# A change to a kernel

A Trainium2 kernel in raw Bass for eight cores. Each change is traced through the code before it is run; then its result is given, and at the end why.

## The inputs

The reference program's inputs, by name, type and shape, before any split over the cores:

~~~text
x: float32 [8, 128, 256]
ctx_2048: float32 [8, 128, 256]
mask_1xSxS2_ff0: float32 [1, 128, 128]
L0_xattn_Wq: float32 [256, 2048]
L0_xattn_bq: float32 [2048]
L0_xattn_Wk: float32 [256, 512]
L0_xattn_bk: float32 [512]
L0_xattn_Wv: float32 [256, 512]
L0_xattn_bv: float32 [512]
L0_xattn_Wo: float32 [2048, 256]
L0_xattn_qn_w: float32 [128]
L0_xattn_kn_w: float32 [128]
L0_ffn_gate_weight: float32 [32, 256]
L0_ffn_gate_up_proj: float32 [32, 192, 256]
L0_ffn_down_proj: float32 [32, 256, 96]
L1_xattn_wq: float32 [256, 256]
L1_xattn_bq: float32 [256]
L1_xattn_wkv: float32 [512, 256]
L1_xattn_bkv: float32 [512]
L1_xattn_wp: float32 [256, 256]
L1_xattn_bp: float32 [256]
L1_ffn_gate_w: float32 [1024, 256]
L1_ffn_gate_b: float32 [1024]
L1_ffn_val_w: float32 [1024, 256]
L1_ffn_val_b: float32 [1024]
L1_ffn_out_w: float32 [256, 1024]
L1_ffn_out_b: float32 [256]
~~~

## The kernel

This version passes the check below. Parts that the changes do not touch are left out, as marked.

~~~python
from contextlib import ExitStack
import concourse.bass as bass
from concourse import mybir
P = 128
BANK = 512
F32 = mybir.dt.float32
F32R = mybir.dt.float32r
BF16 = mybir.dt.bfloat16
ALU = mybir.AluOpType
ACT = mybir.ActivationFunctionType
AX_X = mybir.AxisListType.X
CORES = 8
B, S, D = 8, 128, 256
KC = D // P
NH0, NKV0, HD0 = 16, 4, 128
GH = NH0 // NKV0
NE, TOPK, INTER = 32, 8, 96
# ... lines 18 to 20 left out
GW = EG * INTER
GT = GW // P
NH1 = 16
HD1 = D // NH1
HC = P // HD1
HB = 4
VW = HD1 + 1
LAST1 = D - HB * HD1
HIDDEN = 4 * D
HALF = HIDDEN // 2
QUARTER = HIDDEN // 4
POOLS = 208
QUADRANT = 32
HP = QUADRANT // HD1
HT = HIDDEN // P
RND = 12582912.0
LN_EPS, RMS_EPS = 1e-5, 1e-6
WGU = 2 * KC * GW
WDN = GT * D
WM = WGU + WDN
LEAD = 4
# ... lines 42 to 48 stand in the diff
    (0, D), (D, D), (2 * D, HIDDEN), (2 * D + HIDDEN, HIDDEN), (2 * D + 2 * HIDDEN, D)))
ROWS = 3 * D + 2 * HIDDEN
K_MADE, K_SQ, K_SUMS, K_NORM, K_SCALED, K_TURNED, K_KEPT = range(1, 8)
SIGNALS = """
x_in ctx_in cols_in mask_in bk_in wk_in wv_in gate_in wkv1_in wqp_in bias1_in wf_in0 wf_in1 wf_in2 out_stored
ident ones bk_zeroed head_mask powers key_scale
# ... lines 55 to 59 left out
k1_made k1_kept v1_made v1_kept v1_ready pair_mask keys1
wqp_scale wqp_ready wqp_turned wqp_kept wp_split units_zeroed
wsum gamma_made gamma_ready wf_raw wf_clipped wf_ready
x3_scale x3_ready x3_turned x3_kept q1_made q1_kept0 q1_kept1 s1 s1_max s1_exp p1_turned p1_kept0 p1_kept1
pv1 o1_made o1_by_127 o_ready o_turned o1_kept out1 x2_biased x3_added
# ... lines 65 to 68 left out
def build(nc, io, out):
    with ExitStack() as ctx:
        room = ctx
        def sb(name, shape, dt=F32):
            return room.enter_context(nc.sbuf_tensor(name, shape, dt))
        psum = ctx.enter_context(nc.psum_tensor("psum", [P, 8 * BANK], F32))
        bank = [psum[:, i * BANK:(i + 1) * BANK] for i in range(8)]
# ... lines 76 to 81 left out
        cols = sb("cols", [P, COLS])
        mask = sb("mask", [P, S])
        gate_t = sb("gate_t", [P, KC, NE])
        wkv1 = sb("wkv1", [P, KC, 2 * D])
        wqp = sb("wqp", [P, 2 * KC, D])
# ... lines 87 to 89 left out
        ident = sb("ident", [P, P])
        ones = sb("ones", [P, P])
# ... lines 92 to 99 left out
        w_scale = sb("w_scale", [P, 2 * KC])
# ... lines 101 to 143 left out
        share = sb("share", [P, TOPK])
        cum = sb("cum", [P, TOPK])
        kept = sb("kept", [P, TOPK])
        left = sb("left", [P, TOPK])
# ... lines 148 to 154 stand in the diff
        amax = sb("amax", [P, 4])
        scale = sb("scale", [P, 4])
        inv = sb("inv", [P, 4])
        low = sb("low", [P, 4])
        whole = sb("whole", [P, D])
        centred = sb("centred", [P, D])
        nmax1 = sb("nmax1", [P, NH1])
        rinv1 = sb("rinv1", [P, NH1])
# ... lines 163 to 169 left out
        v1b = sb("v1b", [P, NH1, VW])
# ... lines 171 to 185 left out
        wdl = sb("wdl", [P, WDN], F32R)
        wgh = sb("wgh", [P, 2, WGU], F32R)
        wgl = sb("wgl", [P, 2, WGU], F32R)
        hh = sb("hh", [P, 2, GW], F32R)
# ... lines 190 to 197 stand in the diff
        wp_hi = sb("wp_hi", [P, KC, D], F32R)
        wp_lo = sb("wp_lo", [P, KC, D], F32R)
        o1_127 = sb("o1_127", [P, D])
        attention1.close()
        room = ctx
        units = sb("units", [P, 3 * QUADRANT])
        units_t = sb("units_t", [3 * QUADRANT, P], F32R)
        gate_b = sb("gate_b", [3 * QUADRANT, HIDDEN], F32R)
# ... lines 206 to 209 left out
        hid_rnd = sb("hid_rnd", [P, HIDDEN])
        hid_t = sb("hid_t", [P, HT, S], BF16)
        y = sb("y", [P, D])
        SA, SB, TURN, QA, QB, PT, OT, ACC = 0, 7, 2, 4, 5, 6, 3, 1
        q_bank = (bank[QA], bank[QB])
        s_bank = (bank[SA], bank[SB])
        gu_bank = ((bank[3], bank[4]), (bank[5], bank[6]), (bank[7], bank[0]))
        p1_bank = (bank[0], bank[3])
        q1_bank = (bank[3], bank[0])
        s1_bank = (bank[4], bank[5], bank[6], bank[7])
        H_BANK = (0, 4, 5, 3)
        turned_quarter = lambda i: by_head(bank[H_BANK[i]][:, 0:QUARTER], QUARTER // P)
        turned_place = lambda i: hid_t[:, i * HT // 4:(i + 1) * HT // 4, :]
        LATE = 6
        block = ctx.enter_context(nc.Block())
        def wait_kept(engine, g):
            if g in SPLIT_DOWN:
                engine.wait_ge(s["h_split"], SPLIT_DOWN.index(g) + 1)
            else:
                engine.wait_ge(s["h_kept"], WHOLE_DOWN.index(g) + 1)
        def turned_bank(g):
            return bank[0] if g >= LEAD and g % 2 == 0 else bank[TURN]
        def down_place(g):
            if g < LEAD:
                return wdh[:, :], wdl[:, :]
            i, half = divmod(g - LEAD, 2)
            at = slice(half * WDN, (half + 1) * WDN)
            return wgh[:, i, at], wgl[:, i, at]
        by_head = lambda a, n: a.rearrange("p (h e) -> p h e", h=n)
        spread = lambda a, n: a.rearrange("p (h o) -> p h o", o=1).broadcast_to([P, a.shape[1], n])
        heads = lambda g: slice(g * GH, (g + 1) * GH)
        @block.sync
        def _(sp):
            sp.dma_start(x[:, :], io["x"]).then_inc(s["x_in"], 16)
            sp.dma_start(wkv0[:, 0], io["wk0"]).then_inc(s["wk_in"], 16)
            for g in range(NKV0):
                sp.dma_start(wq[:, g], io["wq"][g]).then_inc(wq_in[g], 16)
                if g == 0:
                    sp.dma_start(cols[:, :], io["cols"]).then_inc(s["cols_in"], 16)
# ... lines 249 to 253 left out
            sp.dma_start(wkv1[:, :, :], io["wkv1"]).then_inc(s["wkv1_in"], 16)
            sp.dma_start(gate_t[:, :, :], io["gate_t"]).then_inc(s["gate_in"], 16)
            sp.dma_start(wqp[:, :, :], io["wqp"]).then_inc(s["wqp_in"], 16)
# ... lines 257 to 266 left out
        def _(pe):
            def turn(to, src, n, signal):
                for c in range(n):
                    last = nc.tensor.transpose(to[:, c * P:(c + 1) * P], src[:, c * P:(c + 1) * P], ident[:, :])
                last.then_inc(s[signal], 1)
            def keep_clock(n, to):
                for _ in range(n):
                    nc.tensor.matmul(to[:, 0:P], ones[:, :], ones[:, :], start=True, stop=True)
            pe.wait_ge(s["ones"], 1)
            keep_clock(WARM_START, bank[QA])
            pe.wait_ge(s["ident"], 2)
# ... lines 278 to 346 left out
            def keys1():
# ... lines 348 to 387 left out
            def weight_sizes(first, end):
                pe.wait_ge(s["wsum"], end)
                nc.tensor.matmul(bank[SB][:, first:end], ones[:, :], wsum[:, first:end], start=True, stop=True).then_inc(s["gamma_made"], 1)
# ... lines 391 to 410 left out
            def gate_up(g):
# ... lines 412 to 415 left out
                if g == 1:
                    pe.wait_ge(s["v1_kept"], 1)
                    pe.wait_ge(s["wqp_kept"], 2)
                if g == 2:
                    pe.wait_ge(s["gamma_ready"], 1)
                if g >= 3:
                    pe.wait_ge(s["weighed"], g - 2)
                if g >= LEAD:
                    pe.wait_ge(s["x_lo"], 1)
                    for half in range(2):
                        pe.wait_ge(s["wgu_lo"], 2 * (g - LEAD) + half + 1)
                        for c in range(KC):
                            at = slice((half * KC + c) * GW, (half * KC + c + 1) * GW)
                            high, low = wgh[:, g % 2, at], wgl[:, g % 2, at]
                            to = gu_bank[g % 3][half][:, 0:GW]
# ... lines 431 to 435 left out
                for half in range(2):
                    for c in range(KC):
                        at = (half * KC + c) * GW
                        last = nc.tensor.matmul(gu_bank[g % 3][half][:, 0:GW], xn_t[:, 1, c, :], wm[:, g, at:at + GW],
                                                start=c == 0, stop=c == KC - 1)
                last.then_inc(s["gate_up"], 1)
            def turn_hidden(g):
# ... lines 443 to 452 left out
                turn(turned_bank(g), h0[:, g % 3], GT, "h_turned")
            def down(g):
                wait_kept(pe, g)
                to = bank[ACC][:, 0:D]
                if g not in SPLIT_DOWN:
                    for t in range(GT):
                        at = WGU + t * D
                        last = nc.tensor.matmul(to, h0_t[:, g % 2, t * P:(t + 1) * P], wm[:, g, at:at + D],
                                                start=False, stop=g == NG - 1 and t == GT - 1)
                else:
                    pe.wait_ge(s["wdn_lo"], SPLIT_DOWN.index(g) + 1)
                    place = down_place(g)
                    for t in range(GT):
                        high, low = (w[:, t * D:(t + 1) * D] for w in place)
                        h_high, h_low = (h[:, g % 2, t * P:(t + 1) * P] for h in (hh, hl))
                        nc.tensor.matmul(to, h_high, high, start=False, stop=False)
                        nc.tensor.matmul(to, h_high, low, start=False, stop=False)
                        last = nc.tensor.matmul(to, h_low, high, start=False, stop=g == NG - 1 and t == GT - 1)
# ... lines 471 to 478 left out
                down(g)
            for g in range(NG - AHEAD, NG):
                if g + 1 < NG:
                    turn_hidden(g + 1)
# ... lines 483 to 508 stand in the diff
                    pe.wait_ge(s[f"p1_kept{j % 2}"], j // 2)
                for r in range(HB):
                    last = nc.tensor.transpose(p1_bank[j % 2][:, r * S:(r + 1) * S], prob1[:, j * HB + r, :], ident[:, :])
                last.then_inc(s["p1_turned"], 1)
            def attend1(j):
                pe.wait_ge(s[f"p1_kept{j % 2}"], j // 2 + 1)
                if j == 0:
                    pe.wait_ge(s["v1_ready"], 1)
                    pe.wait_ge(s["x2_biased"], 1)
                for r in range(HB):
                    h = j * HB + r
                    to = bank[ACC][:, h * VW:(h + 1) * VW] if j < 3 else bank[LATE][:, r * VW:(r + 1) * VW]
                    last = nc.tensor.matmul(to, p1_t[:, j, r * S:(r + 1) * S],
                                            v1b[:, h, :], start=True, stop=True)
                last.then_inc(s["pv1"], 1)
            for c in range(KC):
                scores1(c)
            keep_clock(WARM_MAXIMA, bank[TURN])
            turn_probs1(0)
            keep_clock(WARM_PROBS, bank[TURN])
            turn_probs1(1)
            attend1(0)
            turn_probs1(2)
# ... lines 532 to 538 stand in the diff
            turn(bank[TURN], whole, KC, "o_turned")
            pe.wait_ge(s["o1_kept"], 1)
            pe.wait_ge(s["wp_split"], 2)
            for part in (wp_hi, wp_lo):
                for c in range(KC):
                    last = nc.tensor.matmul(bank[0][:, 0:D], o1_t[:, c, :], part[:, c, :], start=part is wp_hi and c == 0,
                                            stop=part is wp_lo and c == KC - 1)
            last.then_inc(s["out1"], 1)
            keep_clock(WARM_NORM, bank[5])
            pe.wait_ge(s["x4_ready"], 1)
            turn(bank[TURN], whole, KC, "x4_turned")
            pe.wait_ge(s["x4_kept"], 1)
            pe.wait_ge(s["wf_ready"], 2)
            for half in range(2):
                at = slice(half * HALF, (half + 1) * HALF)
                for c in range(KC):
                    last = nc.tensor.matmul(s1_bank[2 + half], x4_t[:, c, :], w_ffn[:, 1, c * HIDDEN:][:, at],
                                            start=c == 0, stop=c == KC - 1)
                    if half == 0 and c == 0:
                        pe.wait_ge(s["x4_ready"], 2)
                        nc.tensor.transpose(bank[TURN][0:3 * QUADRANT, 0:P], units[:, :], ident[:, :]).then_inc(s["x4_turned"], 1)
                last.then_inc(s["mm_val"], 1)
                for c in range(KC):
                    nc.tensor.matmul(s1_bank[half], x4_t[:, c, :], w_ffn[:, 0, c * HIDDEN:][:, at], start=c == 0, stop=False)
# ... lines 563 to 565 left out
                nc.tensor.matmul(s1_bank[half], units_t[:, :], gate_b[:, at], start=False, stop=True).then_inc(s["mm_gate"], 1)
            keep_clock(WARM_HIDDEN, bank[TURN])
            for quarter, signal, n in ((0, "h_ready0", 1), (3, "h_ready1", 1), (1, "h_ready0", 2), (2, "h_ready0", 2)):
                pe.wait_ge(s[signal], n)
                turn(bank[H_BANK[quarter]], hid_rnd[:, quarter * QUARTER:(quarter + 1) * QUARTER], QUARTER // P, "hid_turned")
            pe.wait_ge(s["wf_ready"], 3)
            for i, (quarter, signal, n) in enumerate(((0, "hid_kept1", 1), (3, "hid_kept0", 1), (1, "hid_kept1", 2), (2, "hid_kept0", 2))):
                pe.wait_ge(s[signal], n)
                for r in range(HT // 4):
                    c = quarter * HT // 4 + r
                    last = nc.tensor.matmul(bank[ACC][:, 0:D], hid_t[:, c, :], w_ffn[:, 2, c * D:(c + 1) * D],
# ... lines 577 to 579 left out
        def _(dve):
            steps = [0]
            def chained(ins):
                steps[0] += 1
                ins.then_inc(s["chain"], 1)
                dve.wait_ge(s["chain"], steps[0])
            def moments(n, src):
# ... lines 587 to 589 left out
            def variance(n):
                i = n - 1
                nc.vector.tensor_scalar(vpe[:, i:i + 1], mv[:, i, 1:2], LN_EPS, None, ALU.add).then_inc(s[f"vpe{n}"], 1)
# ... lines 593 to 596 left out
            def normed_and_quantised(n, src, i, floor):
                a = amax[:, i:i + 1]
                moments(n, src)
                nc.vector.tensor_scalar(low[:, i:i + 1], mv[:, n - 1, 1:2], LN_EPS, floor ** 2, ALU.add, ALU.mult).then_inc(s[f"vpe{n}"], 1)
                ins = nc.vector.tensor_scalar(centred[:, :], src, mv[:, n - 1, 0:1], None, ALU.subtract)
                variance(n)
                chained(ins)
                chained(nc.vector.tensor_reduce(a, centred[:, :], AX_X, ALU.max, apply_absolute_value=True))
                dve.wait_ge(s[f"rstd{n}"], 1)
                chained(nc.vector.tensor_scalar(a, a, 1.0 / 127.0, low[:, i:i + 1], ALU.mult, ALU.max))
                inverse = nc.vector.reciprocal(inv[:, i:i + 1], a)
                if n == 3:
                    dve.wait_ge(s["rstd3"], 2)
                    nc.vector.tensor_scalar(scale[:, i:i + 1], a, rstd[:, n - 1:n], None, ALU.mult).then_inc(s["x3_scale"], 1)
                chained(inverse)
                return nc.vector.tensor_scalar(whole[:, :], centred[:, :], inv[:, i:i + 1], RND, ALU.mult, ALU.add)
            nc.vector.memset(ones[:, :], 1.0).then_inc(s["ones"], 1)
# ... lines 614 to 618 left out
            dve.wait_ge(s["cols_in"], 16)
# ... lines 620 to 622 left out
            nc.vector.tensor_reduce(pair_mask[:, :], head_mask[:, :].rearrange("p (i j) -> p j i", j=HP), AX_X, ALU.add
                                    ).then_inc(s["pair_mask"], 1)
            def key_sums():
                dve.wait_ge(s["keys0"], K_SQ)
                chained(nc.vector.tensor_reduce(k_sum[:, 0, :], by_head(k_sq[:, :], NKV0), AX_X, ALU.add))
                nc.vector.tensor_scalar(k_sum[:, 1, :], k_sum[:, 0, :], HD0 * RMS_EPS, None, ALU.add).then_inc(s["keys0"], 1)
            def scale_keys():
                dve.wait_ge(s["keys0"], K_NORM)
                nc.vector.tensor_tensor(by_head(k_scaled[:, :], NKV0), by_head(bank[SA], NKV0), spread(k_norm[:, :], HD0),
                                        ALU.mult).then_inc(s["keys0"], 1)
            def keep_queries(g):
                dve.wait_ge(s["q_made"], g + 1)
                nc.vector.tensor_tensor(by_head(q_t[:, g, :], GH), by_head(q_bank[g % 2], GH),
                                        spread(cols[:, g * GH:(g + 1) * GH], S), ALU.add).then_inc(s["q_kept"], 1)
            def query_sums(g):
                dve.wait_ge(s["ssq"], g + 1)
                nc.vector.tensor_scalar(q_eps[:, heads(g)], bank[TURN][:, D + g * GH:D + (g + 1) * GH], HD0 * RMS_EPS, None,
                                        ALU.add).then_inc(s["q_eps"], 1)
            def masked_scores(g):
# ... lines 642 to 647 left out
                for r in range(GH):
                    h = g * GH + r
                    last = nc.vector.scalar_tensor_tensor(sc[:, g % 2, r * S:(r + 1) * S], s_bank[g % 2][:, r * S:(r + 1) * S],
                                                          q_norm[:, h:h + 1], mask[:, :], ALU.mult, ALU.add)
                last.then_inc(s["scores_read"], 1)
            def largest_scores(g):
                dve.wait_ge(s["scores_read"], g + 1)
                nc.vector.tensor_reduce(nmax[:, heads(g)], by_head(sc[:, g % 2], GH), AX_X, ALU.max, negate=True
# ... lines 656 to 659 left out
            def scales_of_wqp():
                dve.wait_ge(s["wqp_in"], 16)
                for j in range(2):
                    last = nc.vector.tensor_reduce(w_amax[:, j * KC:(j + 1) * KC], wqp[:, j * KC:(j + 1) * KC, :], AX_X, ALU.max,
                                                   apply_absolute_value=True)
                chained(last)
                chained(nc.vector.tensor_scalar(w_scale[:, :], w_amax[:, :], 1.0 / 127.0, 1e-8, ALU.mult, ALU.max))
                nc.vector.reciprocal(w_inv[:, :], w_scale[:, :]).then_inc(s["wqp_scale"], 1)
            def dequantised_wqp():
                dve.wait_ge(s["wqp_scale"], 1)
# ... lines 670 to 676 stand in the diff
                dve.wait_ge(s["pv"], g + 1)
                if g >= 2:
                    dve.wait_ge(s["y0"], g - 1)
                nc.vector.tensor_scalar(o_t[:, g % 2], bank[OT], cols[:, BV0][:, g:g + 1], None, ALU.add).then_inc(s["o_kept"], 1)
# ... lines 681 to 708 left out
            nc.vector.tensor_tensor(x1[:, :], x[:, :], bank[ACC][:, 0:D], ALU.add).then_inc(s["x1_added"], 1)
# ... lines 710 to 712 left out
            nc.vector.tensor_scalar(xn[:, :], x1[:, :], mv[:, 1, 0:1], None, ALU.subtract).then_inc(s["xn2"], 1)
            nc.vector.tensor_scalar(vpe[:, 1:2], mv[:, 1, 1:2], LN_EPS, None, ALU.add).then_inc(s["vpe2"], 1)
            def gammas(n, at):
                dve.wait_ge(s["gamma_made"], n)
                chained(nc.vector.tensor_scalar(gamma[:, at], bank[SB][:, at], 1.0 / (D * HIDDEN), 1e-5, ALU.mult, ALU.max))
                nc.vector.reciprocal(ginv[:, at], gamma[:, at]).then_inc(s["gamma_ready"], 1)
            def low_x():
                dve.wait_ge(s["x_hi"], 1)
                nc.vector.tensor_tensor(xl[:, :, :], xn_t[:, 1], xh[:, :, :].bitcast(F32), ALU.subtract).then_inc(s["x_lo"], 1)
            gammas(1, slice(0, 2))
# ... lines 723 to 726 left out
            nc.vector.tensor_tensor(r_max[:, :], r_max[:, :], rstd[:, 1:2], ALU.mult).then_inc(s["r_max"], 1)
# ... lines 728 to 748 left out
            def weighed_gate_times_up(g):
# ... lines 750 to 752 left out
                for e in range(EG):
                    at = slice(e * INTER, (e + 1) * INTER)
# ... lines 755 to 757 left out
            def clipped_wf(j):
                dve.wait_ge(s["wf_raw"], j + 1)
                nc.vector.tensor_scalar(wf[:, j, :], wf[:, j, :], RND + 1.0, RND - 1.0, ALU.min, ALU.max).then_inc(s["wf_clipped"], 1)
            def ternary_wf(j):
                dve.wait_ge(s["wf_clipped"], j + 1)
                nc.vector.tensor_scalar(w_ffn[:, j, :], wf[:, j, :], RND, None, ALU.subtract).then_inc(s["wf_ready"], 1)
            def low_gate_up(g, half):
                dve.wait_ge(s["wgu_hi"], 2 * (g - LEAD) + half + 1)
                at = slice(half * WGU // 2, (half + 1) * WGU // 2)
                nc.vector.tensor_tensor(wgl[:, g % 2, at], wm[:, g, at], wgh[:, g % 2, at].bitcast(F32), ALU.subtract
                                        ).then_inc(s["wgu_lo"], 1)
            def low_down(g):
                dve.wait_ge(s["wdn_hi"], SPLIT_DOWN.index(g) + 1)
                high, low = down_place(g)
                nc.vector.tensor_tensor(low, wm[:, g, WGU:], high.bitcast(F32), ALU.subtract).then_inc(s["wdn_lo"], 1)
            def low_hidden(g):
                dve.wait_ge(s["h_hi"], SPLIT_DOWN.index(g) + 1)
                nc.vector.tensor_tensor(hl[:, g % 2, :], turned_bank(g)[:, 0:GW], hh[:, g % 2, :].bitcast(F32), ALU.subtract
# ... lines 776 to 802 left out
            weighed_gate_times_up(7)
            low_down(6)
            low_hidden(6)
            clipped_wf(1)
# ... lines 807 to 822 stand in the diff
            def weighted_values(h, n, sums):
                part = sums[:, 0:n * VW].rearrange("p (h d) -> p h d", h=n)
                chained(nc.vector.reciprocal(rinv1[:, h:h + n], part[:, :, HD1]))
                nc.vector.tensor_tensor(by_head(o1[:, h * HD1:(h + n) * HD1], n), part[:, :, 0:HD1], spread(rinv1[:, h:h + n], HD1),
                                        ALU.mult).then_inc(s["o1_made"], 1)
            largest1(0)
            largest1(1)
            largest1(2)
            keep_probs1(0)
            largest1(3)
            keep_probs1(1)
            ternary_wf(1)
            chained(nc.vector.memset(o1[:, D + 1:], 127.0 * 1e-8))
            keep_probs1(3)
            dve.wait_ge(s["pv1"], 3)
            weighted_values(0, NH1 - HB, bank[ACC])
            dve.wait_ge(s["o1_made"], 1)
            chained(nc.vector.tensor_reduce(o1[:, D:D + 1], o1[:, 0:LAST1], AX_X, ALU.max, apply_absolute_value=True))
            dve.wait_ge(s["pv1"], 4)
            weighted_values(NH1 - HB, HB, bank[LATE])
            dve.wait_ge(s["o1_made"], 2)
            chained(nc.vector.tensor_reduce(amax[:, 1:2], o1[:, LAST1:], AX_X, ALU.max, apply_absolute_value=True))
            chained(nc.vector.reciprocal(inv[:, 1:2], amax[:, 1:2]))
            dve.wait_ge(s["o1_by_127"], 2)
            nc.vector.tensor_scalar(whole[:, :], o1_127[:, :], inv[:, 1:2], RND, ALU.mult, ALU.add).then_inc(s["o_ready"], 1)
            scaled = nc.vector.tensor_scalar(scale[:, 1:2], amax[:, 1:2], 1.0 / 127.0, None, ALU.mult)
# ... lines 849 to 851 left out
            nc.vector.scalar_tensor_tensor(x3[:, :], bank[0][:, 0:D], scale[:, 1:2], x2b[:, :], ALU.mult, ALU.add
                                           ).then_inc(s["x3_added"], 1)
            dve.wait_ge(s["x3_added"], 1)
            normed_and_quantised(4, x3[:, :], 2, 1e-5 / 127.0).then_inc(s["x4_ready"], 1)
            dve.wait_ge(s["rstd4"], 2)
            for j in range(2):
                last = nc.vector.scalar_tensor_tensor(unit[:, j:j + 1], amax[:, 2:3], rstd[:, 3:4], gamma[:, j:j + 1], ALU.mult, ALU.mult)
# ... lines 859 to 862 left out
            for row in range(2):
                nc.vector.tensor_copy(units[:, row * QUADRANT:row * QUADRANT + 1], unit_hi[:, :].bitcast(F32))
            nc.vector.tensor_tensor(units[:, 2 * QUADRANT:2 * QUADRANT + 1], inv_unit[:, :], unit_hi[:, :].bitcast(F32), ALU.subtract
                                    ).then_inc(s["x4_ready"], 1)
            chained(nc.vector.memset(hid[:, HIDDEN + 1:], 1e-5))
            halves = [slice(half * HALF, (half + 1) * HALF) for half in range(2)]
            for half in range(2):
                dve.wait_ge(s["mm_val"], half + 1)
                nc.vector.scalar_tensor_tensor(val[:, halves[half]], bank[6 + half], unit[:, 1:2], bias1[:, BVAL][:, halves[half]],
                                               ALU.mult, ALU.add).then_inc(s["val_biased"], 1)
            def hidden(half):
                dve.wait_ge(s["gate_silu"], half + 1)
                dve.wait_ge(s["val_biased"], half + 1)
                at = slice(half * HALF + POOLS, (half + 1) * HALF)
                nc.vector.tensor_tensor(hid[:, at], gate_s[:, at], val[:, at], ALU.mult).then_inc(s["hid_dve"], 1)
            largest = lambda to, src: nc.vector.tensor_reduce(to, src, AX_X, ALU.max, apply_absolute_value=True)
# ... lines 879 to 881 left out
            first = largest(hid[:, HIDDEN:HIDDEN + 1], hid[:, 0:HALF])
            hidden(1)
            chained(first)
# ... lines 885 to 890 left out
            for at in (slice(0, QUARTER), slice(QUARTER, 3 * QUARTER)):
                nc.vector.tensor_scalar(hid_rnd[:, at], hid_127[:, at], inv[:, 3:4], RND, ALU.mult, ALU.add).then_inc(s["h_ready0"], 1)
            nc.vector.tensor_scalar(unit[:, 2:3], amax[:, 3:4], gamma[:, 2:3], 1.0 / 127.0, ALU.mult, ALU.mult)
            for i, quarter in ((1, 3), (3, 2)):
                dve.wait_ge(s["hid_turned"], i + 1)
                nc.vector.tensor_scalar(turned_place(quarter), turned_quarter(quarter), RND, None, ALU.subtract).then_inc(s["hid_kept0"], 1)
            dve.wait_ge(s["ffn_out"], 1)
            dve.wait_ge(s["x3_biased"], 1)
            nc.vector.scalar_tensor_tensor(y[:, :], bank[ACC][:, 0:D], unit[:, 2:3], x3b[:, :], ALU.mult, ALU.add).then_inc(s["done"], 1)
        @block.scalar
        def _(act):
# ... lines 902 to 904 left out
            act.wait_ge(s["ones"], 1)
            nc.scalar.activation(seen[:, 0:1], ones[:, 0:1], ACT.Exp)
            def keep_x(n):
                act.wait_ge(s[f"x{n}_turned"], 1)
                nc.scalar.activation(xn_t[:, n - 1], by_head(bank[TURN][:, 0:D], KC), ACT.Copy).then_inc(s[f"x{n}_kept"], 1)
            def keep_keys():
                act.wait_ge(s["keys0"], K_TURNED)
                act.wait_ge(s["key_scale"], 1)
                nc.scalar.activation(k_t[:, :], bank[PT], ACT.Copy, scale=key_scale[:, 0:1]).then_inc(s["keys0"], 1)
# ... lines 914 to 918 left out
            def exps(g):
# ... lines 920 to 922 left out
                for r in range(GH):
                    h = g * GH + r
                    last = nc.scalar.activation(prob[:, g % 2, r * S:(r + 1) * S], sc[:, g % 2, r * S:(r + 1) * S], ACT.Exp,
                                                bias=nmax[:, h:h + 1], accum_out=rsum[:, h:h + 1])
                last.then_inc(s["exps"], 1)
            def keep_probs(g):
# ... lines 929 to 931 left out
                nc.scalar.activation(p_t[:, g % 2], bank[PT], ACT.Copy).then_inc(s["p_kept"], 1)
            def keep_out(g):
# ... lines 934 to 936 left out
                nc.scalar.activation(o_t[:, g % 2], bank[OT], ACT.Identity, bias=cols[:, BV0][:, g:g + 1]).then_inc(s["o_kept"], 1)
            keep_x(1)
            act.wait_ge(s["keys0"], K_MADE)
            nc.scalar.activation(k_sq[:, :], bank[SA], ACT.Square).then_inc(s["keys0"], 1)
# ... lines 941 to 944 left out
            act.wait_ge(s["cols_in"], 16)
# ... lines 946 to 949 left out
            nc.scalar.activation(v[:, :], bank[ACC], ACT.Copy).then_inc(s["v_kept"], 1)
# ... lines 951 to 957 left out
            def sizes(j):
                act.wait_ge(s[f"wf_in{j}"], 16)
                act.wait_ge(s["q_made"], NKV0)
                if j == 2:
                    act.wait_ge(s["down"], 1)
                    own, src = wm[:, 0, 0:KC * HIDDEN], wf[:, j, :]
                else:
                    own, src = wq[:, j * KC:(j + 1) * KC], wf[:, j, :].rearrange("p (g c n) -> p g c n", g=KC, c=KC)
                nc.scalar.activation(own, src, ACT.Abs, accum_out=wsum[:, j:j + 1]).then_inc(s["wsum"], 1)
            act.wait_ge(s["k1_made"], 1)
            for c in range(KC):
                last = nc.scalar.activation(k1_t[:, c, :], bank[QA][:, c * S:(c + 1) * S], ACT.Identity, bias=cols[:, BK1][:, c:c + 1])
# ... lines 970 to 972 left out
            act.wait_ge(s["v1_made"], 1)
            nc.scalar.activation(v1[:, :], bank[QB][:, 0:D], ACT.Copy).then_inc(s["v1_kept"], 1)
            keep_x(2)
            act.wait_ge(s["x2_kept"], 1)
# ... lines 977 to 983 stand in the diff
            def silus(g):
                act.wait_ge(s["gate_up"], g + 1)
                if g >= 2:
                    act.wait_ge(s["weighed"], g - 1)
                nc.scalar.activation(silu[:, g % 2, :], gu_bank[g % 3][0][:, 0:GW], ACT.Silu, scale=rstd[:, 1:2]).then_inc(s["silu"], 1)
            def keep_hidden(g):
# ... lines 990 to 992 left out
                if g not in SPLIT_DOWN:
                    nc.scalar.activation(h0_t[:, g % 2, :], turned_bank(g)[:, 0:GW], ACT.Copy).then_inc(s["h_kept"], 1)
                else:
                    nc.scalar.activation(hh[:, g % 2, :], turned_bank(g)[:, 0:GW], ACT.Copy).then_inc(s["h_hi"], 1)
            def high_gate_up(g, half):
# ... lines 998 to 1000 left out
                at = slice(half * WGU // 2, (half + 1) * WGU // 2)
                nc.scalar.activation(wgh[:, g % 2, at], wm[:, g, at], ACT.Copy).then_inc(s["wgu_hi"], 1)
            def high_down(g):
# ... lines 1004 to 1008 left out
                nc.scalar.activation(down_place(g)[0], wm[:, g, WGU:], ACT.Copy).then_inc(s["wdn_hi"], 1)
            def raw_wf(j):
                act.wait_ge(s["gamma_ready"], 2 if j == 2 else 1)
                nc.scalar.activation(wf[:, j, :], wf[:, j, :], ACT.Copy, bias=RND, scale=ginv[:, j:j + 1]).then_inc(s["wf_raw"], 1)
# ... lines 1013 to 1038 left out
            silus(7)
            keep_hidden(5)
            high_down(6)
            keep_hidden(6)
            sizes(2)
# ... lines 1044 to 1060 stand in the diff
            act.wait_ge(s["p1_turned"], 3)
            nc.scalar.activation(p1_t[:, 2, :], p1_bank[0], ACT.Copy).then_inc(s["p1_kept0"], 1)
            act.wait_ge(s["bias1_in"], 16)
            nc.scalar.activation(gate_b[:, :], bias1[0:3 * QUADRANT, BG], ACT.Copy).then_inc(s["gate_b_split"], 1)
            for n, at in ((1, slice(0, LAST1)), (2, slice(LAST1, D))):
                act.wait_ge(s["o1_made"], n)
                nc.scalar.activation(o1_127[:, at], o1[:, at], ACT.Copy, scale=127.0).then_inc(s["o1_by_127"], 1)
            act.wait_ge(s["o_turned"], 1)
            nc.scalar.activation(o1_t[:, :, :], by_head(bank[TURN][:, 0:D], KC), ACT.Copy, bias=-RND).then_inc(s["o1_kept"], 1)
            nc.scalar.activation(seen[:, 1:2], ident[:, 0:1], ACT.Silu)
            act.wait_ge(s["wf_clipped"], 3)
            nc.scalar.activation(w_ffn[:, 2, :], wf[:, 2, :], ACT.Copy, bias=-RND).then_inc(s["wf_ready"], 1)
            act.wait_ge(s["x4_turned"], 1)
            nc.scalar.activation(x4_t[:, :, :], by_head(bank[TURN][:, 0:D], KC), ACT.Copy, bias=-RND).then_inc(s["x4_kept"], 1)
            act.wait_ge(s["x4_turned"], 2)
            nc.scalar.activation(units_t[:, :], bank[TURN][0:3 * QUADRANT, 0:P], ACT.Copy).then_inc(s["x4_kept"], 1)
            for half in range(2):
                act.wait_ge(s["mm_gate"], half + 1)
                nc.scalar.activation(gate_s[:, half * HALF:(half + 1) * HALF], s1_bank[half], ACT.Silu, scale=unit[:, 0:1]
                                     ).then_inc(s["gate_silu"], 1)
            for half in range(2):
                at = slice(half * HALF, (half + 1) * HALF)
                act.wait_ge(s["hid_dve"], half + 1)
                act.wait_ge(s["hid_pool"], half + 1)
                nc.scalar.activation(hid_127[:, at], hid[:, at], ACT.Copy, scale=127.0).then_inc(s["hid_by_127"], 1)
            act.wait_ge(s["h_inv"], 1)
            act.wait_ge(s["hid_by_127"], 2)
            nc.scalar.activation(hid_rnd[:, 3 * QUARTER:], hid_127[:, 3 * QUARTER:], ACT.Copy, bias=RND, scale=inv[:, 3:4]
                                 ).then_inc(s["h_ready1"], 1)
            for i, quarter in ((0, 0), (2, 1)):
                act.wait_ge(s["hid_turned"], i + 1)
                nc.scalar.activation(turned_place(quarter), turned_quarter(quarter), ACT.Copy, bias=-RND).then_inc(s["hid_kept1"], 1)
        @block.gpsimd
        def _(pool):
            nc.gpsimd.memset(ident[:, :], 0.0).then_inc(s["ident"], 1)
            nc.gpsimd.memset(pos_half[:, :], 0.5).then_inc(s["powers"], 1)
            nc.gpsimd.memset(neg_half[:, :], -0.5).then_inc(s["powers"], 1)
            pool.wait_ge(s["ident"], 1)
            nc.gpsimd.affine_select(out=ident[:, :], in_=ident[:, :], compare_op=ALU.not_equal, fill=1.0,
                                    base=0, pattern=[[-1, P]], channel_multiplier=1).then_inc(s["ident"], 1)
# ... lines 1101 to 1106 left out
            nc.gpsimd.memset(head_mask[:, :], float(HD1) ** -0.5).then_inc(s["head_mask"], 1)
            pool.wait_ge(s["head_mask"], 1)
            nc.gpsimd.affine_select(out=head_mask[:, :], in_=head_mask[:, :], compare_op=ALU.is_ge, fill=0.0,
                                    base=0, pattern=[[-HD1, HC]], channel_multiplier=1).then_inc(s["head_mask"], 1)
            pool.wait_ge(s["head_mask"], 2)
            nc.gpsimd.affine_select(out=head_mask[:, :], in_=head_mask[:, :], compare_op=ALU.is_ge, fill=0.0,
                                    base=HD1 - 1, pattern=[[HD1, HC]], channel_multiplier=-1).then_inc(s["head_mask"], 1)
# ... lines 1114 to 1116 left out
            def normed_probs(g):
# ... lines 1118 to 1120 left out
                nc.gpsimd.tensor_tensor(by_head(probn[:, g % 2], GH), by_head(prob[:, g % 2], GH), spread(rinv[:, heads(g)], S),
                                        ALU.mult).then_inc(s["probs"], 1)
# ... lines 1123 to 1127 left out
            normed_probs(0)
            query_norms(3)
            normed_probs(1)
            normed_probs(2)
            normed_probs(3)
# ... lines 1133 to 1138 stand in the diff
                spread_keys(c)
            inverse_std(2)
            pool.wait_ge(s["gate_up"], 1)
            nc.gpsimd.memset(v1b[:, :, HD1:VW], 1.0)
            pool.wait_ge(s["weighed"], NG)
# ... lines 1144 to 1146 left out
            nc.gpsimd.tensor_tensor(v1b[:, :, 0:HD1], by_head(v1[:, :], NH1), by_head(bias1[:, BV1], NH1), ALU.add).then_inc(s["v1_ready"], 1)
            def floor_and_inverse_std(n, i):
                pool.wait_ge(s[f"vpe{n}"], 1)
                nc.gpsimd.tensor_tensor(low[:, i:i + 1], low[:, i:i + 1], pos_half[:, :], ALU.pow).then_inc(s[f"rstd{n}"], 1)
                inverse_std(n, 2)
# ... lines 1152 to 1158 stand in the diff
            nc.gpsimd.tensor_tensor(low_row, bias1[QUADRANT:QUADRANT + 1, BG], low_row.bitcast(F32), ALU.subtract
                                    ).then_inc(s["gate_b_split"], 1)
            pool.wait_ge(s["gate_b_split"], 2)
            floor_and_inverse_std(4, 2)
            pool.wait_ge(s["x4_ready"], 2)
            nc.gpsimd.tensor_tensor(x3b[:, :], x3[:, :], bias1[:, BO], ALU.add).then_inc(s["x3_biased"], 1)
            for half in range(2):
                pool.wait_ge(s["gate_silu"], half + 1)
                pool.wait_ge(s["val_biased"], half + 1)
                at = slice(half * HALF, half * HALF + POOLS)
                nc.gpsimd.tensor_tensor(hid[:, at], gate_s[:, at], val[:, at], ALU.mult).then_inc(s["hid_pool"], 1)
def lay_out(i):
    import numpy as np
    a = {n: np.asarray(w) for n, w in i.items()}
# ... lines 1173 to 1185 stand in the diff
    shared = {
# ... lines 1187 to 1194 stand in the diff
    }
    shared = {f"in_{n}": np.ascontiguousarray(w) for n, w in shared.items()}
    return [{**shared, "in_x": np.ascontiguousarray(a["x"][b]), "in_ctx_t": np.ascontiguousarray(chunked(a["ctx_2048"][b].T))}
            for b in range(CORES)]
def kernel(**inputs):
    import numpy as np
# ... lines 1201 to 1208 left out
    return np.stack([r.results[b]["out"] for b in range(CORES)])
~~~

## The check

Each version is built for the chip and then run in the instruction-level simulator with its race detector on. The run must end, and the outputs must be finite and agree with the reference within bounds. A version can fail by a data race, a semaphore race, a deadlock, NaN or inf, wrong values, a read of memory that it has not written, or a refusal by the build. The simulator fills memory that was never written with NaN and refuses most reads of bytes that still belong to an earlier tile.

## Change 1, to the kernel above

~~~diff
--- before.py
+++ after.py
@@ -42,7 +42,7 @@
 AHEAD = 3
 SPLIT_DOWN = (1, 3, 4, 5, 6)
 WHOLE_DOWN = tuple(g for g in range(NG) if g not in SPLIT_DOWN)
-WARM_START, WARM_KEYS, WARM_QUERY, WARM_MAXIMA, WARM_NORM, WARM_PROBS, WARM_LAST, WARM_OUT, WARM_HIDDEN = 11, 1, 12, 6, 15, 2, 1, 6, 15
+WARM_START, WARM_KEYS, WARM_QUERY, WARM_MAXIMA, WARM_NORM, WARM_PROBS, WARM_OUT, WARM_HIDDEN = 11, 1, 6, 6, 15, 2, 6, 15
 BQ0, BV0, QN, KN, BQ1, BK1 = (slice(a, a + n) for a, n in ((0, NH0), (16, NKV0), (20, 1), (21, 1), (22, KC), (24, KC)))
 COLS = 26
 BV1, BP, BG, BVAL, BO = (slice(a, a + n) for a, n in (
@@ -148,7 +148,9 @@
         find = sb("find", [P, TOPK])
         comb = sb("comb", [P, NE])
         kd = sb("kd", [P, KC, HP, S])
-        wqp_t = sb("wqp_t", [P, 2, KC, D])
+        wq_whole = sb("wq_whole", [P, KC, D], BF16)
+        wp_t = sb("wp_t", [P, KC, D])
+        q1_bias = sb("q1_bias", [P, KC, S])
         gamma = sb("gamma", [P, 3])
         ginv = sb("ginv", [P, 3])
         w_ffn = sb("w_ffn", [P, 3, KC * HIDDEN], BF16)
@@ -190,8 +192,9 @@
         hl = sb("hl", [P, 2, GW], F32R)
         split.close()
         room = attention1
-        x_dq = sb("x_dq", [P, D])
-        x3_t = sb("x3_t", [P, KC, S])
+        diag = sb("diag", [P, S])
+        token_scale = sb("token_scale", [P, S])
+        x3_t = sb("x3_t", [P, KC, S], BF16)
         q1_t = sb("q1_t", [P, KC, S])
         prob1 = sb("prob1", [P, NH1, S])
         p1_t = sb("p1_t", [P, 4, HB * S])
@@ -483,26 +486,31 @@
                 down(g)
                 if g == NG - 2:
                     weight_sizes(2, 3)
-            keep_clock(WARM_QUERY, bank[5])
+            quadrant = lambda j: slice(j * QUADRANT, (j + 1) * QUADRANT)
+            place = lambda j, c: s1_bank[j][:, c * HP * S:(c + 1) * HP * S]
+            pe.wait_ge(s["keys1"], KC)
+            pe.wait_ge(s["gamma_ready"], 2)
+            for c in range(KC):
+                for j in range(4):
+                    nc.tensor.matmul(place(j, c), q1_bias[quadrant(j), c, :], kd[quadrant(j), c, :, :], start=c == 0, stop=False)
+            keep_clock(WARM_QUERY, bank[TURN])
             pe.wait_ge(s["x3_ready"], 1)
-            turn(bank[TURN], x_dq, KC, "x3_turned")
+            turn(bank[TURN], whole, KC, "x3_turned")
             pe.wait_ge(s["x3_kept"], 1)
+            pe.wait_ge(s["x2_biased"], 1)
+            nc.tensor.matmul(bank[ACC][:, 0:S], ones[:, :], diag[:, :], start=True, stop=True).then_inc(s["x3_turned"], 1)
+            pe.wait_ge(s["x3_kept"], 2)
             pe.wait_ge(s["wqp_kept"], 2)
             for j in range(KC):
                 for c in range(KC):
-                    last = nc.tensor.matmul(q1_bank[j][:, 0:S], wqp_t[:, 0, c, j * P:(j + 1) * P], x3_t[:, c, :],
+                    last = nc.tensor.matmul(q1_bank[j][:, 0:S], wq_whole[:, c, j * P:(j + 1) * P], x3_t[:, c, :],
                                             start=c == 0, stop=c == KC - 1)
                 last.then_inc(s["q1_made"], 1)
             def scores1(c):
                 pe.wait_ge(s[f"q1_kept{c}"], 1)
-                pe.wait_ge(s["keys1"], c + 1)
-                pe.wait_ge(s["gamma_ready"], 2)
                 for j in range(4):
-                    rows = slice(j * QUADRANT, (j + 1) * QUADRANT)
-                    last = nc.tensor.matmul(s1_bank[j][:, c * HP * S:(c + 1) * HP * S], q1_t[rows, c, :], kd[rows, c, :, :],
-                                            start=True, stop=True)
-                    if c == KC - 1:
-                        last.then_inc(s["s1"], 1)
+                    last = nc.tensor.matmul(place(j, c), q1_t[quadrant(j), c, :], kd[quadrant(j), c, :, :], start=False, stop=c == KC - 1)
+                last.then_inc(s["s1"], 1)
             def turn_probs1(j):
                 pe.wait_ge(s["s1_exp"], j + 1)
                 if j >= 2:
@@ -532,7 +540,6 @@
             attend1(1)
             turn_probs1(3)
             attend1(2)
-            keep_clock(WARM_LAST, bank[TURN])
             attend1(3)
             keep_clock(WARM_OUT, bank[5])
             pe.wait_ge(s["o_ready"], 1)
@@ -670,7 +677,9 @@
                 for r in range(2 * KC):
                     last = nc.vector.tensor_scalar(wqp[:, r, :], wqp[:, r, :], w_inv[:, r:r + 1], RND, ALU.mult, ALU.add)
                 chained(last)
-                for r in range(2 * KC):
+                for r in range(KC):
+                    nc.vector.tensor_scalar(wqp[:, r, :], wqp[:, r, :], RND, None, ALU.subtract)
+                for r in range(KC, 2 * KC):
                     last = nc.vector.tensor_scalar(wqp[:, r, :], wqp[:, r, :], RND, w_scale[:, r:r + 1], ALU.subtract, ALU.mult)
                 last.then_inc(s["wqp_ready"], 1)
             def keep_out(g):
@@ -807,16 +816,20 @@
             gammas(2, slice(2, 3))
             dve.wait_ge(s["down"], NG)
             x2 = bank[ACC][:, 0:D]
-            chained(normed_and_quantised(3, x2, 0, 1e-8))
-            dve.wait_ge(s["x3_scale"], 1)
-            nc.vector.tensor_scalar(x_dq[:, :], whole[:, :], RND, scale[:, 0:1], ALU.subtract, ALU.mult).then_inc(s["x3_ready"], 1)
+            normed_and_quantised(3, x2, 0, 1e-8).then_inc(s["x3_ready"], 1)
             nc.vector.tensor_tensor(x2b[:, :], x2, bias1[:, BP], ALU.add).then_inc(s["x2_biased"], 1)
-            dve.wait_ge(s["q1_made"], 2)
-            nc.vector.tensor_scalar(q1_t[:, 1, :], q1_bank[1][:, 0:S], cols[:, BQ1][:, 1:2], None, ALU.add).then_inc(s["q1_kept1"], 1)
-            def largest1(j):
-                dve.wait_ge(s["s1"], j + 1)
-                nc.vector.tensor_reduce(nmax1[:, j * HB:(j + 1) * HB], by_head(s1_bank[j], HB), AX_X, ALU.max, negate=True
-                                        ).then_inc(s["s1_max"], 1)
+            dve.wait_ge(s["x3_turned"], 2)
+            chained(nc.vector.tensor_copy(token_scale[:, :], bank[ACC][:, 0:S]))
+            for c in range(KC):
+                dve.wait_ge(s["q1_made"], c + 1)
+                nc.vector.scalar_tensor_tensor(q1_t[:, c, :], q1_bank[c][:, 0:S], w_scale[:, c:c + 1], token_scale[:, :],
+                                               ALU.mult, ALU.mult).then_inc(s[f"q1_kept{c}"], 1)
+            def largest1(n):
+                c, pair = divmod(n, 2)
+                dve.wait_ge(s["s1"], c + 1)
+                four = psum[:, 4 * BANK:8 * BANK].rearrange("p (j c i k) -> p j c i k", j=4, c=KC, i=HP)[:, 2 * pair:2 * pair + 2, c]
+                nc.vector.tensor_reduce(nmax1[:, n * HB:(n + 1) * HB].rearrange("p (j i) -> p j i", j=2), four, AX_X, ALU.max,
+                                        negate=True).then_inc(s["s1_max"], 1)
             def keep_probs1(j):
                 dve.wait_ge(s["p1_turned"], j + 1)
                 nc.vector.tensor_copy(p1_t[:, j, :], p1_bank[j % 2]).then_inc(s[f"p1_kept{j % 2}"], 1)
@@ -977,7 +990,7 @@
             nc.scalar.activation(xh[:, :, :], xn_t[:, 1], ACT.Copy).then_inc(s["x_hi"], 1)
             for j in range(2):
                 act.wait_ge(s["wqp_turned"], j + 1)
-                nc.scalar.activation(wqp_t[:, j], by_head(bank[(SA, PT)[j]], KC), ACT.Copy).then_inc(s["wqp_kept"], 1)
+                nc.scalar.activation((wq_whole, wp_t)[j][:, :, :], by_head(bank[(SA, PT)[j]], KC), ACT.Copy).then_inc(s["wqp_kept"], 1)
             act.wait_ge(s["r_max"], 1)
             nc.scalar.activation(r_ex[:, :], bank[TURN][:, D:D + NE], ACT.Exp, bias=r_max[:, 0:1], scale=rstd[:, 1:2], accum_out=r_sum[:, 0:1]
                                  ).then_inc(s["ex"], 1)
@@ -1044,17 +1057,19 @@
             keep_hidden(7)
             nc.scalar.activation(seen[:, 0:1], ident[:, 0:1], ACT.Exp)
             act.wait_ge(s["down"], NG)
-            nc.scalar.activation(wp_hi[:, :, :], wqp_t[:, 1], ACT.Copy).then_inc(s["wp_split"], 1)
+            nc.scalar.activation(wp_hi[:, :, :], wp_t[:, :, :], ACT.Copy).then_inc(s["wp_split"], 1)
             raw_wf(2)
+            act.wait_ge(s["x3_scale"], 1)
+            nc.scalar.activation(diag[:, :], ident[:, :], ACT.Copy, scale=scale[:, 0:1]).then_inc(s["x3_kept"], 1)
             act.wait_ge(s["x3_turned"], 1)
-            nc.scalar.activation(x3_t[:, :, :], by_head(bank[TURN][:, 0:D], KC), ACT.Copy).then_inc(s["x3_kept"], 1)
-            act.wait_ge(s["q1_made"], 1)
-            nc.scalar.activation(q1_t[:, 0, :], q1_bank[0][:, 0:S], ACT.Identity, bias=cols[:, BQ1][:, 0:1]).then_inc(s["q1_kept0"], 1)
-            def exps1(j):
-                act.wait_ge(s["s1_max"], j + 1)
+            nc.scalar.activation(x3_t[:, :, :], by_head(bank[TURN][:, 0:D], KC), ACT.Copy, bias=-RND).then_inc(s["x3_kept"], 1)
+            def exps1(n):
+                act.wait_ge(s["s1_max"], n + 1)
+                c, pair = divmod(n, 2)
                 for r in range(HB):
-                    h = j * HB + r
-                    last = nc.scalar.activation(prob1[:, h, :], s1_bank[j][:, r * S:(r + 1) * S], ACT.Exp, bias=nmax1[:, h:h + 1])
+                    h = n * HB + r
+                    at = (c * HP + r % HP) * S
+                    last = nc.scalar.activation(prob1[:, h, :], s1_bank[2 * pair + r // HP][:, at:at + S], ACT.Exp, bias=nmax1[:, h:h + 1])
                 last.then_inc(s["s1_exp"], 1)
             for j in range(4):
                 exps1(j)
@@ -1133,6 +1148,8 @@
             def spread_keys(c):
                 keys = k1_t[:, c, :].rearrange("p (o e) -> p o e", o=1).broadcast_to([P, HP, S])
                 nc.gpsimd.tensor_tensor(kd[:, c], keys, spread(pair_mask[:, :], S), ALU.mult).then_inc(s["keys1"], 1)
+            pool.wait_ge(s["cols_in"], 16)
+            nc.gpsimd.tensor_copy(q1_bias[:, :, :], spread(cols[:, BQ1], S))
             pool.wait_ge(s["pair_mask"], 1)
             pool.wait_ge(s["k1_kept"], 1)
             for c in range(KC):
@@ -1152,7 +1169,7 @@
             floor_and_inverse_std(3, 0)
             pool.wait_ge(s["x3_ready"], 1)
             pool.wait_ge(s["wp_split"], 1)
-            nc.gpsimd.tensor_tensor(wp_lo[:, :, :], wqp_t[:, 1], wp_hi[:, :, :].bitcast(F32), ALU.subtract).then_inc(s["wp_split"], 1)
+            nc.gpsimd.tensor_tensor(wp_lo[:, :, :], wp_t[:, :, :], wp_hi[:, :, :].bitcast(F32), ALU.subtract).then_inc(s["wp_split"], 1)
             pool.wait_ge(s["wp_split"], 2)
             pool.wait_ge(s["gate_b_split"], 1)
             low_row = gate_b[QUADRANT:QUADRANT + 1, :]
@@ -1173,13 +1190,10 @@
     def chunked(w):
         return w.reshape(-1, P, w.shape[1]).transpose(1, 0, 2)
     wq = chunked(a["L0_xattn_Wq"]).reshape(P, KC, NKV0, GH * HD0).transpose(2, 0, 1, 3)
-    c, p = np.divmod(np.arange(D), P)
-    own = (HB * (p // QUADRANT) + HP * c + p % QUADRANT // HD1) * HD1 + p % HD1
-    wkv1 = np.concatenate([a["L1_xattn_wkv"][:D][own], a["L1_xattn_wkv"][D:]])
     cols = np.concatenate([
         a["L0_xattn_bq"].reshape(NH0, HD0).T, a["L0_xattn_bv"].reshape(NKV0, HD0).T,
         a["L0_xattn_qn_w"][:, None], a["L0_xattn_kn_w"][:, None],
-        a["L1_xattn_bq"][own].reshape(KC, P).T, a["L1_xattn_bkv"][:D][own].reshape(KC, P).T], axis=1)
+        a["L1_xattn_bq"].reshape(KC, P).T, a["L1_xattn_bkv"][:D].reshape(KC, P).T], axis=1)
     gu = a["L0_ffn_gate_up_proj"]
     inner = [w.reshape(NG, GW, KC, P).transpose(0, 3, 2, 1).reshape(NG, P, KC * GW) for w in (gu[:, :INTER], gu[:, INTER:])]
     down = a["L0_ffn_down_proj"].transpose(0, 2, 1).reshape(NG, GT, P, D).transpose(0, 2, 1, 3).reshape(NG, P, GT * D)
@@ -1187,8 +1201,8 @@
         "wk0": chunked(a["L0_xattn_Wk"]), "wv0": chunked(a["L0_xattn_Wv"]), "wq": wq, "wo": chunked(a["L0_xattn_Wo"]),
         "bk": a["L0_xattn_bk"][None], "cols": cols, "mask": a["mask_1xSxS2_ff0"][0],
         "gate_t": chunked(a["L0_ffn_gate_weight"].T), "wm": np.concatenate([*inner, down], axis=2),
-        "wkv1": chunked(wkv1.T),
-        "wqp": np.concatenate([w.reshape(KC, P, D) for w in (a["L1_xattn_wq"][own], a["L1_xattn_wp"])]).transpose(1, 0, 2),
+        "wkv1": chunked(a["L1_xattn_wkv"].T),
+        "wqp": np.concatenate([w.reshape(KC, P, D) for w in (a["L1_xattn_wq"], a["L1_xattn_wp"])]).transpose(1, 0, 2),
         "gate_w": chunked(a["L1_ffn_gate_w"].T).reshape(P, -1), "val_w": chunked(a["L1_ffn_val_w"].T).reshape(P, -1),
         "out_w": chunked(a["L1_ffn_out_w"].T).reshape(P, -1),
         "bias1": np.concatenate([a["L1_xattn_bkv"][D:], a["L1_xattn_bp"], a["L1_ffn_gate_b"], a["L1_ffn_val_b"], a["L1_ffn_out_b"]]),
~~~

### Trace

**Step 1. Hunks in order.**
- Constants: `WARM_QUERY` goes 12 to 6 and `WARM_LAST` is dropped.
- Buffers: `wqp_t` is replaced by `wq_whole` (bf16), `wp_t` and `q1_bias`. `x_dq` is replaced by `diag` and `token_scale`, and `x3_t` becomes bf16.
- PE: bias products go into banks 4 to 7 ahead of the queries. The warm-up moves to bank 2, and a `ones` by `diag` product goes to bank 1. `scores1` accumulates and signals `s1` once per `c`.
- PE: the warm-up before `attend1(3)` is removed.
- DVE: the wq half of `wqp` stays in whole numbers. `token_scale`, both `q1_t` chunks and `largest1(n)` are new, the last over two banks and one `c`.
- ACT: `wq_whole`/`wp_t`, `diag`, `x3_t` with `-RND`, and `exps1(n)` over two banks.
- Pool: `q1_bias` copy; `wp_lo` from `wp_t`.
- Host: the permutation `own` is removed.

**Step 2. Space.** `wqp_t` took 4096 B per partition. The new trio takes 1024 + 2048 + 1024 = 4096. In `attention1`, 2048 B become 512 + 512 + 512. There is no growth.

**Step 3. Is `q1_bias` written before PE reads it?** Pool waits `cols_in` 16 and copies, with no increment of its own. It then runs `spread_keys(0)` and `spread_keys(1)`, each raising `keys1`. PE waits `keys1` >= 2. Each Q7 core takes instructions in order, and an instruction completes when all eight are done, so the second increment follows the copy on every core. `spread(cols[:, BQ1], S)` gives [128, 2, 128], the shape of the output. The scope holding `q1_bias` is opened in lines left out, so earlier owners of those bytes cannot be checked.

**Step 4. Bias products in banks 4 to 7.** HP = 2, so `place(j, 0)` is columns 0:256 and `place(j, 1)` is 256:512 of `s1_bank[j]`. For c = 0, `start=True` clears the bank's bits and writes the left half. For c = 1, `start=False` meets clear bits and overwrites. `scores1` later adds where bits are set, so both halves hold bias plus query product. Each 32-row tile j has its own bank, so two row tiles never share one.

Are earlier readers finished? Bank 7 holds the weight size read by `gammas(2)`; PE waits `gamma_ready` >= 2. Gate-up group 7 used banks 5 and 6, group 6 used 3 and 4. Their results go through `turn_hidden(6)` and `turn_hidden(7)`, whose waits are left out, and `down(7)` waits for the kept copy of group 7. Bank 2 was read by `keep_hidden(7)`, which that same wait covers before the new warm-up.

**Step 5. Query chain.** `x3_ready` now follows `whole`, and PE turns it into bank 2. ACT waits `x3_scale` >= 1, writes `diag`, and raises `x3_kept` to 1. ACT then waits `x3_turned` >= 1, writes `x3_t`, and raises it to 2. PE waits `x3_kept` 1 and `x2_biased`, writes bank 1 and raises `x3_turned` to 2. DVE copies `token_scale` only then. Each semaphore has one incrementing engine and the waits form no cycle.

`ones` transposed times `diag` puts token s's scale in column s on every partition. Does the bf16 lose value? Both operands are whole numbers up to 127 in size, which are exact. `w_scale[:, c]` is the scale of output row c*128+p, matching the partitions of `q1_bank[c]`. The `wp` half keeps its scale.

**Step 6. Head order without `own`.** Channel c*128+p belongs to head 8c + p//16. Quadrant j holds heads 8c+2j and 8c+2j+1. For n = 0, r = 3: head 3, bank `s1_bank[1]`, column 128. For n = 1, r = 0: head 4, bank `s1_bank[2]`, column 0. For n = 3, r = 3: head 15, bank `s1_bank[3]`, column 384. All agree with the layout. `four` has shape [128, 2, 2, 128] and the output is [128, 2, 2], in the same order. The values agree.

**Step 7. Bank reuse later.** `attend1(3)` writes bank 6 after `p1_kept1` >= 2, which needs `turn_probs1(3)` and thus `s1_exp` >= 4. Every reader of banks 4 to 7 is finished, including for the bank 5 warm-up. `q1_bank` banks 3 and 0 are rewritten by `turn_probs1` only after `s1_exp`, behind the DVE reads. The dropped warm-up had no wait attached.

**Step 8. What separates `largest1(0)` from `scores1(1)`?** `scores1(0)` ends with `last.then_inc(s["s1"], 1)`, so `s1` = 1 after only the left halves. `scores1(1)` waits for `q1_kept1` >= 1 and nothing else, then writes columns 256:512 of banks 4, 5, 6 and 7. On DVE, the op raising `q1_kept1` is directly followed by `largest1(0)`, which waits `s1` >= 1 and reads columns 0:256 of banks 4 and 5.

PE is released by `q1_kept1` at about the moment DVE turns to the reduction. PE never waits for `s1_max` here, and DVE needs only `s1` = 1. The bytes are disjoint, but bank and partitions are the same. The Trainium skill's PSUM page says a TensorE write and a VectorE read on one bank and quadrant at once raise a collision, even at disjoint columns. Nothing orders these two.

**Step 9. ACT against DVE.** `exps1(0)` starts at `s1_max` = 1 and reads banks 4 and 5, left halves, in four activations. DVE goes on to `largest1(1)` in banks 6 and 7, then `largest1(2)`, which waits only for `s1` >= 2 and reads the right halves of banks 4 and 5. No wait on `s1_exp` stands before it. The same PSUM page counts read against read as a collision too. Formerly `largest1(j)` and `exps1(j)` each owned bank j, and `s1` rose only when a bank's last product was done. Both separations are gone.

**Step 10. Weighing.** Arithmetic, layout, space and the semaphore cycle all hold. The earliest fault expected is the unordered access to banks 4 and 5 by PE in `scores1(1)` and DVE in `largest1(0)`, followed by ACT and DVE in `exps1(0)` and `largest1(2)`. stands; the remaining doubt is whether the detector judges by bank or by bytes; by bytes alone, these accesses are disjoint. The forecast is a PSUM bank conflict.

Verdict before the run: it fails with a data race (chance of passing: 36 in 100).

### Result

The version failed with a data race.

~~~text
PsumBankConflict: PSUM bank conflict (core 0): DVE READ(psum) and the earlier PE WRITE(psum) both use PSUM bank 4, partitions 0-31, and nothing orders them: the earlier instruction is PE instruction #312 and engine DVE is only synchronized with PE instructions through #311.
Prior Instruction I-531 :  PE Matmult wait:S[q1_kept1]>=1 out=[dt.float32@psum_set+2304:[[4096, 128], [1, 256]]] in=[dt.float32@kd_set+256:[[512, 32], [1, 256]], dt.float32@q1_t_set+128:[[256, 32], [1, 128]]] start_tensor_calc=False stop_tensor_calc=True tile_size=(32, 128) tile_position=(0, 0) 
Current Instruction I-958 : DVE TensorReduce wait:S[s1]>=1 out=[dt.float32@nmax1_set:[[16, 128], [1, 4]]] in=[dt.float32@psum_set+2048:[[4096, 128], [512, 2], [128, 2], [1, 128]]] op=AluOpType.max axis=AxisListType.X negate=True  update:S[s1_max]++1
~~~

## Trying a fix

Step 8 found this: PE #312 is the first product of `scores1(1)`, in bank 4, and `s1` >= 1 covers PE only through #311. `largest1` must wait for `s1` >= KC. Step 9's slip needs `s1_exp` >= n - 1 before `largest1(2)` and `largest1(3)`.

~~~diff
--- before.py
+++ after.py
@@ -827,5 +827,7 @@
             def largest1(n):
                 c, pair = divmod(n, 2)
-                dve.wait_ge(s["s1"], c + 1)
+                dve.wait_ge(s["s1"], KC)
+                if n >= 2:
+                    dve.wait_ge(s["s1_exp"], n - 1)
                 four = psum[:, 4 * BANK:8 * BANK].rearrange("p (j c i k) -> p j c i k", j=4, c=KC, i=HP)[:, 2 * pair:2 * pair + 2, c]
                 nc.vector.tensor_reduce(nmax1[:, n * HB:(n + 1) * HB].rearrange("p (j i) -> p j i", j=2), four, AX_X, ALU.max,
~~~

With `s1` >= 2 every score write in banks 4 to 7 is complete before any reduction. `exps1(0)` then finishes before `largest1(2)`, and `exps1(1)` before `largest1(3)`, so no bank is read by two engines. No cycle arises: those two exponentials need only `s1_max` 1 and 2, raised earlier. No space is added. A later conflict or wrong values hidden by the first stop remain the risk, a modest one. Chance of passing: 87 in 100.

The patched version passed the check.

The run confirms that the version with both waits passes the simulator's check; it was not run on a chip. This is a cure. It gives up the overlap of `largest1(0)` and `largest1(1)` with `scores1(1)`. By the printed lines, `s1_exp` >= 2 before `scores1(1)` would order both pairs too, but whether such a version passes the check was not run. "no bank is read by two engines" is false: DVE and ACT read each in turn. The `s1_exp` wait was not tested alone.

## Why change 1 failed

The rule that decides is the PSUM page's of the Trainium skill: two engines may not use one bank and 32-partition quadrant at once, disjoint columns and two reads included.

The first kernel was protected by `if c == KC - 1:`, which raised `s1` only after a bank's last product.

A chip can be harmed too whenever the two accesses overlap in time: the page measured error 1004 and wrong reads for such overlaps. This kernel on a chip: not run.

The trace in hindsight. The forecast was right, and step 8 decided it. The result settles step 10's doubt: for two engines in PSUM the checker judges by bank and partitions, not bytes. Step 9's second fault, `exps1(0)` against `largest1(2)`, is real by the printed lines but was not reported; the patched version orders that pair, so no run shows it alone. The trace did not name three more unordered pairs in the changed version: `largest1(1)` on DVE against the writes of `scores1(1)` in banks 6 and 7, `exps1(0)` and `exps1(1)` on ACT against the writes of `scores1(1)`, and `exps1(1)` against `largest1(3)` in banks 6 and 7. The two added waits order these too. Steps 3 and 4 rested partly on left-out lines, the scope of `q1_bias` and the waits of `turn_hidden`, and both said so.

To carry over. When a change lets readers start on a PSUM bank after the first of several phases of matmul output, check that waits order every two accesses by different engines to the same bank and 32-partition quadrant, a read against a read included, even at disjoint columns.
